# A change to a kernel

A Trainium2 kernel in raw Bass for eight cores. Each change is traced through the code before it is run; then its result is given, and at the end why.

## The inputs

From the reference program:

~~~python
kernel_name = 'mk_macaron_d1_jaxref_1024_ad44dd'
def setup_inputs(seed: int = 0):
    np.random.seed(seed)
    _w = jnp.asarray
    def _L0_attn_setup():
        import jax, jax.numpy as jnp
        import numpy as np
        EMBED_DIM = 1024
        NUM_HEADS = 16
        D_K = EMBED_DIM // NUM_HEADS
        MAX_LEN = 1024
        BATCH = 4
        SEQ = 1024
        key = jax.random.key(seed)
        ks = jax.random.split(key, 6)
        s = 1.0 / np.sqrt(EMBED_DIM)
        return {'x': jax.random.normal(ks[0], (BATCH, SEQ, EMBED_DIM), jnp.float32), 'Wq': jax.random.normal(ks[1], (EMBED_DIM, EMBED_DIM), jnp.float32) * s, 'bq': jnp.zeros((EMBED_DIM,), jnp.float32), 'Wk': jax.random.normal(ks[2], (EMBED_DIM, EMBED_DIM), jnp.float32) * s, 'bk': jnp.zeros((EMBED_DIM,), jnp.float32), 'Wv': jax.random.normal(ks[3], (EMBED_DIM, EMBED_DIM), jnp.float32) * s, 'bv': jnp.zeros((EMBED_DIM,), jnp.float32), 'Wo': jax.random.normal(ks[4], (EMBED_DIM, EMBED_DIM), jnp.float32) * s, 'bo': jnp.zeros((EMBED_DIM,), jnp.float32), 'rel_table': jax.random.normal(ks[5], (2 * MAX_LEN - 1, D_K), jnp.float32)}
    _L0_attn_in = _L0_attn_setup()
    def _L0_ffn_setup():
        import jax, jax.numpy as jnp
        import numpy as np
        DM = 1024
        NEXPERTS = 32
        EXPERTSETS = 4
        EXPERTSIZE = 32
        BATCH, SEQ = (4, 2048)
        key = jax.random.key(seed)
        k0, k1, k2, k3 = jax.random.split(key, 4)
        scale = 0.02
        x = jax.random.normal(k0, (BATCH, SEQ, DM), jnp.float32)
        controller = jax.random.normal(k1, (DM, NEXPERTS, EXPERTSETS), jnp.float32) * scale
        f1 = jax.random.normal(k2, (DM, NEXPERTS, EXPERTSETS, EXPERTSIZE), jnp.float32) * scale
        bias = jnp.zeros((NEXPERTS, EXPERTSETS, EXPERTSIZE), jnp.float32)
        f2 = jax.random.normal(k3, (NEXPERTS, EXPERTSETS, EXPERTSIZE, DM), jnp.float32) * scale
        return {'x': x, 'controller': controller, 'f1': f1, 'bias': bias, 'f2': f2}
    _L0_ffn_in = _L0_ffn_setup()
    _d = {
        "L0_attn_x": _L0_attn_in["x"],
        "L0_attn_Wq": _L0_attn_in["Wq"],
        "L0_attn_bq": _L0_attn_in["bq"],
        "L0_attn_Wk": _L0_attn_in["Wk"],
        "L0_attn_bk": _L0_attn_in["bk"],
        "L0_attn_Wv": _L0_attn_in["Wv"],
        "L0_attn_bv": _L0_attn_in["bv"],
        "L0_attn_Wo": _L0_attn_in["Wo"],
        "L0_attn_bo": _L0_attn_in["bo"],
        "L0_attn_rel_table": _L0_attn_in["rel_table"],
        "L0_ffn_controller": _L0_ffn_in["controller"],
        "L0_ffn_f1": _L0_ffn_in["f1"],
        "L0_ffn_bias": _L0_ffn_in["bias"],
        "L0_ffn_f2": _L0_ffn_in["f2"],
    }
    _x0 = _d["L0_attn_x"]
    _d["L0_attn_x"] = jax.random.normal(jax.random.fold_in(jax.random.key(seed), 1), (8, 2048, 1024), dtype=_x0.dtype)
    del _x0
    return _d
~~~

## The kernel

This version passes the check below. Parts that the changes do not touch are left out, as marked.

~~~python
import numpy as np
from contextlib import ExitStack
import concourse.bass as bass
import concourse.mybir as mybir
from concourse.bass_utils import run_bass_kernel_spmd
from concourse.ap import AP
F32 = mybir.dt.float32
AF = mybir.ActivationFunctionType
ALU = mybir.AluOpType
AX = mybir.AxisListType
S = 2048
DM = 1024
NPAIR = 8
NT = 16
NES = 128
TG = 32
FF = 32
NG = 64
QW = 2175
SCRW = 52736
class Bld:
    ENGS = ("sync", "gpsimd", "tensor", "vector", "scalar")
    def __init__(self, nc, stack):
        self.nc = nc
        self.stack = stack
        self.th = {e: [] for e in self.ENGS}
        self.sems = {}
        self.cnt = {}
    def sem(self, name):
        self.sems[name] = self.stack.enter_context(self.nc.semaphore(name))
        self.cnt[name] = 0
    def wait(self, eng, semname, val):
        if val is None or val <= 0:
            return
        s = self.sems[semname]
        self.th[eng].append(lambda e, s=s, v=val: e.wait_ge(s, v))
    def op(self, eng, fn, inc=None, n=1):
        if inc is None:
            self.th[eng].append(fn)
            return None
        self.cnt[inc] += n
        s = self.sems[inc]
        self.th[eng].append(lambda e, fn=fn, s=s, n=n: fn(e).then_inc(s, n))
        return self.cnt[inc]
    def dma(self, eng, out, in_, inc):
        return self.op(eng, lambda e, o=out, i=in_: e.dma_start(out=o, in_=i),
                       inc=inc, n=16)
def build_nc():
    nc = bass.Bass("TRN2", target_bir_lowering=False)
    x = nc.dram_tensor("x", [S, DM], F32, kind="ExternalInput").ap()
    wqt = nc.dram_tensor("wqt", [DM, DM], F32, kind="ExternalInput").ap()
    wkt = nc.dram_tensor("wkt", [DM, DM], F32, kind="ExternalInput").ap()
    wvt = nc.dram_tensor("wvt", [DM, DM], F32, kind="ExternalInput").ap()
    wot = nc.dram_tensor("wot", [DM, DM], F32, kind="ExternalInput").ap()
    bqs = nc.dram_tensor("bqs", [128, 8], F32, kind="ExternalInput").ap()
    bks = nc.dram_tensor("bks", [128, 8], F32, kind="ExternalInput").ap()
    bvrep = nc.dram_tensor("bvrep", [128, DM], F32, kind="ExternalInput").ap()
    borep = nc.dram_tensor("borep", [128, DM], F32, kind="ExternalInput").ap()
    gttd = nc.dram_tensor("gttd", [128, 2047], F32, kind="ExternalInput").ap()
    ctrlc = nc.dram_tensor("ctrlc", [128, 1024], F32, kind="ExternalInput").ap()
    f1p = nc.dram_tensor("f1p", [NES * FF, DM], F32, kind="ExternalInput").ap()
    f1bs = nc.dram_tensor("f1bs", [128, 32], F32, kind="ExternalInput").ap()
    f2r = nc.dram_tensor("f2r", [NES * FF, DM], F32, kind="ExternalInput").ap()
    identh = nc.dram_tensor("identh", [128, 128], F32, kind="ExternalInput").ap()
    maskh = nc.dram_tensor("maskh", [128, 128], F32, kind="ExternalInput").ap()
    tie4h = nc.dram_tensor("tie4h", [128, 128], F32, kind="ExternalInput").ap()
    out = nc.dram_tensor("out", [S, DM], F32, kind="ExternalOutput").ap()
    xs1 = nc.dram_tensor("xs1", [S, DM], F32).ap()
    xs2 = nc.dram_tensor("xs2", [S, DM], F32).ap()
    aofm = nc.dram_tensor("aofm", [DM, S], F32).ap()
    qsl = nc.dram_tensor("qsl", [3 * 256, QW], F32).ap()
    hts = nc.dram_tensor("hts", [4 * 128, 4096], F32).ap()
    itb = nc.dram_tensor("itb", [NES * NG, DM], F32).ap()
    with ExitStack() as stack:
        SCR = stack.enter_context(nc.sbuf_tensor("SCR", [128, SCRW], F32))
        IDENT = stack.enter_context(nc.sbuf_tensor("IDENT", [128, 128], F32))
        TIE4 = stack.enter_context(nc.sbuf_tensor("TIE4", [128, 128], F32))
        EPS = stack.enter_context(nc.sbuf_tensor("EPS", [128, 1], F32))
        PS = stack.enter_context(nc.psum_tensor("PS", [128, 4096], F32))
        b = Bld(nc, stack)
        DMA_SEMS = ("ld", "sx", "so", "sp", "fba", "fbb", "fbc",
                    "fbd", "qwa", "qwb", "qwc", "gra", "grb", "grc",
                    "iwa", "iwb", "iwc", "xta", "xtb",
                    "aow", "aox", "yxa", "yxb", "yxc", "yxd",
                    "ysa", "ysb", "ysc", "ysd", "lxa", "lxb", "lxc", "lxd", "wo", "af",
                    "rga", "rgb", "rgc", "rgd", "rha", "rhb", "rhc", "rhd",
                    "wka", "wva", "wqa", "hsa", "hsb", "hca", "hcb")
        for s_ in DMA_SEMS + ("gm", "pe", "ac", "ve"):
            b.sem(s_)
        def barrier(eng, skip):
            for s_ in DMA_SEMS + ("gm", "pe", "ac", "ve"):
                if s_ not in skip:
                    b.wait(eng, s_, b.cnt[s_])
        def scr(lo, hi, p0=0, p1=128):
            return SCR[p0:p1, lo:hi]
        BVR = 5120
        BQ = 7168
        BK = 7176
        STT = 7184
        XA = 7296
        HBASE = XA + 16384
        TAIL = HBASE + 16384
        b.dma("sync", SCR[:, BQ:BQ + 8], bqs[:, :], "ld")
        b.dma("sync", SCR[:, BK:BK + 8], bks[:, :], "ld")
        b.dma("sync", IDENT[:, :], identh[:, :], "ld")
        b.dma("sync", TIE4[:, :], tie4h[:, :], "ld")
        consts_ld = b.cnt["ld"]
        b.op("gpsimd", lambda e: e.memset(EPS[:, :], 1e-5), inc="gm", n=1)
        consts_gp = b.cnt["gm"]
        def ap(off, dims, p0=0, np_=128):
            return AP(SCR[:, :].tensor, p0 * SCRW + off, [[SCRW, np_]] + dims)
        def pap(off, dims, p0=0, np_=128):
            return AP(PS[:, :].tensor, PS[:, :].offset + p0 * 4096 + off,
                      [[4096, np_]] + dims)
        def wt(eng, *toks):
            for t in toks:
                if t is not None:
                    b.wait(eng, t[0], t[1])
        SEM = {"tensor": "pe", "scalar": "ac", "vector": "ve", "gpsimd": "gm"}
        def do(eng, fn, sig=True):
            if not sig:
                b.op(eng, fn)
                return None
            return (SEM[eng], b.op(eng, fn, inc=SEM[eng]))
        def dma(eng, out, in_, sem):
            return (sem, b.dma(eng, out, in_, sem))
        def mm(out, lhsT, rhs, start, stop, sig=False, tr=False):
            if tr:
                return do("tensor", lambda e: e.matmul(
                    out, lhsT, rhs, start=start, stop=stop,
                    is_transpose=True), sig)
            return do("tensor", lambda e: e.matmul(
                out, lhsT, rhs, start=start, stop=stop), sig)
        def emit_ln_tile(t, src, dst, ready, dst_free):
            SUM, SQ, MEAN, VAR, RSTD, SMALL = (STT, STT + 16, STT + 32,
                                               STT + 48, STT + 64, STT + 80)
            def st(base):
                return scr(base + t, base + t + 1)
            x_ap, h_ap = ap(src, [[1, 1024]]), ap(dst, [[1, 1024]])
            wt("scalar", ready, *dst_free)
            sq = do("scalar", lambda e: e.activation(
                h_ap, x_ap, AF.Square, accum_out=st(SQ)))
            wt("vector", ready)
            v = do("vector", lambda e: e.reduce_sum(st(SUM), x_ap, axis=AX.X))
            wt("vector", v)
            v = do("vector", lambda e: e.tensor_scalar(
                st(MEAN), st(SUM), 1.0 / DM, None, ALU.mult))
            wt("vector", v)
            v = do("vector", lambda e: e.tensor_tensor(
                st(SMALL), st(MEAN), st(MEAN), ALU.mult))
            wt("vector", v, sq)
            v = do("vector", lambda e: e.scalar_tensor_tensor(
                st(VAR), st(SQ), 1.0 / DM, st(SMALL), ALU.mult, ALU.subtract))
            wt("scalar", v)
            a = do("scalar", lambda e: e.activation(
                st(VAR), st(VAR), AF.Ln, bias=EPS[:, 0:1], scale=1.0))
            wt("scalar", a)
            a = do("scalar", lambda e: e.activation(
                st(RSTD), st(VAR), AF.Exp, scale=-0.5))
            wt("vector", a)
            return do("vector", lambda e: e.tensor_scalar(
                h_ap, x_ap, st(MEAN), st(RSTD), ALU.subtract, ALU.mult))
        def emit_ffn(src_hbm, attn=None, dst_hbm=None):
            PT, PRM, LG, BDM, BD, RM = 0, 2048, 4096, 4096, 4608, 4864
            W1 = [TAIL + 2048 * i for i in range(4)]
            W2 = [TAIL + 2048 * i + 1024 for i in range(4)]
            ITS = (5120, TAIL + 8192, TAIL + 10240)
            FB, MASK = TAIL + 12288, TAIL + 12320
            SUM, SQ, MEAN, VAR, RSTD, SMALL = (STT, STT + 16, STT + 32,
                                               STT + 48, STT + 64, STT + 80)
            if attn is None:
                D, H, G = XA, HBASE, 4
                CT, HFM = 5120, TAIL + 8192
            else:
                D, H, G = HBASE, XA, 2
                CT, HFM, BO = TAIL + 10240, TAIL + 8192, TAIL + 11264
                XT = (TAIL, TAIL + 1024)
            for eng in Bld.ENGS:
                barrier(eng, () if attn is None or eng in ("sync", "gpsimd")
                        else ("aow", "aox"))
            WSEM = ("fba", "fbb", "fbc", "fbd")
            w_ld = {}
            w_rd = {}
            def load_weights(c):
                if c >= 32:
                    return
                k = c % 4
                if c >= 4:
                    wt("sync", w_rd[c - 4])
                dma("sync", ap(W1[k], [[1, 1024]]),
                    f1p[128 * c:128 * (c + 1), :], WSEM[k])
                w_ld[c] = dma("sync", ap(W2[k], [[1, 1024]]),
                              f2r[128 * c:128 * (c + 1), :], WSEM[k])
            x_ld = []
            LXS = ("lxa", "lxb", "lxc", "lxd")
            if attn is None:
                ct_ld = dma("sync", ap(CT, [[1, 1024]]), ctrlc[:, :], "ld")
                for ch in range(4):
                    x_ld.append(dma(
                        "sync", ap(D + 4096 * ch, [[DM, 4], [1, DM]]),
                        AP(src_hbm.tensor, src_hbm.offset + 512 * DM * ch,
                           [[DM, 128], [128 * DM, 4], [1, DM]]), LXS[ch]))
            else:
                a_ld = []
                def load_ao(part):
                    for m in range(4, 8):
                        tok = dma("sync",
                                  ap(attn["aof"] + 2048 * m + 512 * part,
                                     [[1, 512]]),
                                  AP(aofm.tensor, 128 * m * S + 512 * part,
                                     [[S, 128], [1, 512]]), LXS[part])
                    a_ld.append(tok)
                load_ao(0)
                for t in range(2):
                    x_ld.append(dma("sync", ap(XT[t], [[1, 1024]]),
                                    src_hbm[128 * t:128 * (t + 1), :],
                                    ("xta", "xtb")[t]))
                bo_ld = dma("sync", ap(BO, [[1, 1024]]), borep[:, :], "sx")
                ct_ld = dma("sync", ap(CT, [[1, 1024]]), ctrlc[:, :], "ld")
                for part in range(1, 4):
                    load_ao(part)
            dma("sync", ap(FB, [[1, 32]]), f1bs[:, :], "ld")
            mk_ld = dma("sync", ap(MASK, [[1, 128]]), maskh[:, :], "ld")
            if attn is None:
                for c in range(4):
                    load_weights(c)
            else:
                ct_ld = mk_ld
            npair, pair_free = [0], [None, None, None]
            nsing, sing_free = [0], [(), ()]
            def next_pair():
                k = npair[0] % 3
                npair[0] += 1
                return k
            def next_single():
                k = nsing[0] % 2
                nsing[0] += 1
                return k
            zero = do("vector", lambda e: e.memset(ap(BD, [[1, 256]]), 0.0))
            sum_t, sq_t, h_t = {}, {}, {}
            def emit_sums(ch):
                wt("vector", x_ld[ch])
                sum_t[ch] = do("vector", lambda e: e.reduce_sum(
                    scr(SUM + 4 * ch, SUM + 4 * ch + 4),
                    ap(D + 4096 * ch, [[DM, 4], [1, DM]]), axis=AX.X))
                wt("scalar", x_ld[ch])
                for t in range(4 * ch, 4 * ch + 4):
                    sq_t[ch] = do("scalar", lambda e, t=t: e.activation(
                        ap(H + 1024 * t, [[1, 1024]]),
                        ap(D + 1024 * t, [[1, 1024]]), AF.Square,
                        accum_out=scr(SQ + t, SQ + t + 1)))
            def emit_h(ch):
                def st(base):
                    return scr(base + 4 * ch, base + 4 * ch + 4)
                wt("vector", sum_t[ch])
                v = do("vector", lambda e: e.tensor_scalar(
                    st(MEAN), st(SUM), 1.0 / DM, None, ALU.mult))
                wt("vector", v)
                v = do("vector", lambda e: e.tensor_tensor(
                    st(SMALL), st(MEAN), st(MEAN), ALU.mult))
                wt("vector", v, sq_t[ch])
                v = do("vector", lambda e: e.scalar_tensor_tensor(
                    st(VAR), st(SQ), 1.0 / DM, st(SMALL),
                    ALU.mult, ALU.subtract))
                wt("scalar", v)
                a = do("scalar", lambda e: e.activation(
                    st(VAR), st(VAR), AF.Ln, bias=EPS[:, 0:1], scale=1.0))
                wt("scalar", a)
                a = do("scalar", lambda e: e.activation(
                    st(RSTD), st(VAR), AF.Exp, scale=-0.5))
                wt("vector", a)
                for t in range(4 * ch, 4 * ch + 4):
                    h_t[t] = do("vector", lambda e, t=t: e.tensor_scalar(
                        ap(H + 1024 * t, [[1, 1024]]),
                        ap(D + 1024 * t, [[1, 1024]]),
                        scr(MEAN + t, MEAN + t + 1),
                        scr(RSTD + t, RSTD + t + 1),
                        ALU.subtract, ALU.mult))
            hfm_t, lg_t, prm_t, pt_t = {}, {}, {}, {}
            def emit_tr(t):
                k = next_pair()
                wt("tensor", h_t[t], pair_free[k])
                for m in range(8):
                    tok = mm(PS[:, 1024 * k + 128 * m:
                                1024 * k + 128 * (m + 1)],
                             ap(H + 1024 * t + 128 * m, [[1, 128]]),
                             IDENT[:, :], True, True, sig=(m == 7), tr=True)
                dst = ap(HFM + 128 * (t % G), [[128 * G, 8], [1, 128]])
                src = PS[:, 1024 * k:1024 * (k + 1)]
                before = lg_t.get(t // G - 1)
                if t % 4 == 3:
                    wt("vector", tok, before)
                    hfm_t[t] = do("vector", lambda e: e.tensor_copy(dst, src))
                else:
                    wt("scalar", tok, before)
                    hfm_t[t] = do("scalar", lambda e: e.activation(
                        dst, src, AF.Copy, scale=1.0))
                pair_free[k] = hfm_t[t]
            def emit_logits(ch):
                k = next_single()
                wt("tensor", ct_ld, *sing_free[k],
                   *(hfm_t[t] for t in range(G * ch, G * ch + G)))
                bank, w = 3072 + 512 * k, 128 * G
                for m in range(8):
                    lg_t[ch] = mm(PS[:, bank:bank + w],
                                  ap(CT + 128 * m, [[1, 128]]),
                                  ap(HFM + w * m, [[1, w]]),
                                  m == 0, m == 7, sig=(m == 7))
                wt("vector", lg_t[ch], prm_t.get(ch - 1))
                v = do("vector", lambda e: e.tensor_tensor(
                    ap(LG, [[1, w]]), PS[:, bank:bank + w],
                    AP(TIE4[:, :].tensor, 0, [[128, 128], [0, G], [1, 128]]),
                    ALU.add))
                sing_free[k] = (v,)
                wt("vector", v)
                v = do("vector", lambda e: e.reduce_max(
                    ap(RM, [[1, 4 * G]]), ap(LG, [[32, 4 * G], [1, 32]]),
                    axis=AX.X))
                wt("vector", v)
                if attn is not None and ch == 0:
                    wt("vector", *attn["ao"])
                prm_t[ch] = do("vector", lambda e: e.tensor_tensor(
                    ap(PRM + w * ch, [[32, 4 * G], [1, 32]]),
                    ap(LG, [[32, 4 * G], [1, 32]]),
                    ap(RM, [[1, 4 * G], [0, 32]]), ALU.is_equal))
            def emit_pt(ch):
                k = next_single()
                bank, w = 3072 + 512 * k, 128 * G
                wt("tensor", prm_t[ch], *sing_free[k])
                for i in range(G):
                    tok = mm(PS[:, bank + 128 * i:bank + 128 * (i + 1)],
                             ap(PRM + w * ch + 128 * i, [[1, 128]]),
                             IDENT[:, :], True, True, sig=(i == G - 1), tr=True)
                wt("scalar", tok)
                pt_t[ch] = do("scalar", lambda e: e.activation(
                    ap(PT + w * ch, [[1, w]]), PS[:, bank:bank + w],
                    AF.Copy, scale=1.0))
                sing_free[k] = (pt_t[ch],)
            if attn is None:
                emit_sums(0)
                emit_sums(1)
                emit_h(0)
                for ch in range(4):
                    for t in range(4 * ch, 4 * ch + 4):
                        emit_tr(t)
                    if ch + 2 < 4:
                        emit_sums(ch + 2)
                    if ch + 1 < 4:
                        emit_h(ch + 1)
                    if ch >= 1:
                        emit_pt(ch - 1)
                    emit_logits(ch)
                emit_pt(3)
            else:
                WO, AOF = attn["wo"], attn["aof"]
                st_tok = [None] * NT
                def after(t):
                    if t % 2 == 0 and t >= 2:
                        emit_logits(t // 2 - 1)
                    if t < NT:
                        emit_tr(t)
                    if t % 2 == 1 and t >= 3:
                        emit_pt(t // 2 - 1)
                o_k, o_t = {}, {}
                def emit_o(t, ms):
                    if ms[0] == 0:
                        o_k[t] = next_pair()
                        wt("tensor", pair_free[o_k[t]])
                    if ms[-1] == 7 and t % 4 == 0:
                        wt("tensor", a_ld[t // 4])
                    for nb in range(2):
                        bank = 1024 * o_k[t] + 512 * nb
                        for m in ms:
                            o_t[t] = mm(PS[:, bank:bank + 512],
                                        ap(AOF + 2048 * m + 128 * t,
                                           [[1, 128]]),
                                        ap(WO[m] + 512 * nb, [[1, 512]]),
                                        m == 0, m == 7,
                                        sig=(nb == 1 and m == 7))
                emit_o(0, range(4))
                emit_o(1, range(4))
                for t in range(NT):
                    emit_o(t, range(8) if t >= 2 else range(4, 8))
                    k, tok = o_k[t], o_t[t]
                    xo = ap(XT[t % 2], [[1, 1024]])
                    wt("vector", tok, x_ld[t], bo_ld)
                    y = do("vector", lambda e, xo=xo, k=k: e.tensor_tensor(
                        xo, PS[:, 1024 * k:1024 * (k + 1)], xo, ALU.add))
                    pair_free[k] = y
                    wt("vector", y)
                    y = do("vector", lambda e, xo=xo: e.tensor_tensor(
                        xo, xo, ap(BO, [[1, 1024]]), ALU.add))
                    wt("sync", y)
                    st_tok[t] = dma("sync", dst_hbm[128 * t:128 * (t + 1), :],
                                    xo, ("so", "sp")[t % 2])
                    h_t[t] = emit_ln_tile(t, XT[t % 2], H + 1024 * t, y, ())
                    if t + 2 < NT:
                        wt("sync", st_tok[t], h_t[t])
                        x_ld.append(dma(
                            "sync", xo, src_hbm[128 * (t + 2):128 * (t + 3), :],
                            ("xta", "xtb")[t % 2]))
                    if t >= 1:
                        after(t - 1)
                after(NT - 1)
                after(NT)
                emit_pt(NT // 2 - 1)
            if attn is not None:
                wt("sync", ("pe", b.cnt["pe"]), *st_tok[NT - 2:])
                for c in range(4):
                    load_weights(c)
            bdm_t, bdm_free = {}, {}
            d_t = {}
            def emit_bdm(eg, t):
                i = 16 * eg + t
                if i == 0:
                    wt("vector", mk_ld, prm_t[NT // G - 1])
                wt("vector", pt_t[t // G], bdm_free.get(i - 4))
                bdm_t[i] = do("vector", lambda e: e.tensor_tensor(
                    ap(BDM + 128 * (i % 4), [[32, 4], [1, 32]]),
                    ap(PT + 128 * t + 32 * eg, [[0, 4], [1, 32]]),
                    ap(MASK, [[32, 4], [1, 32]]), ALU.mult))
            def emit_dispatch(eg, t):
                i = 16 * eg + t
                k = next_pair()
                wt("tensor", h_t[15] if i == 0 else None, bdm_t[i],
                   pair_free[k])
                for m in range(8):
                    tok = mm(PS[:, 1024 * k + 128 * m:1024 * k + 128 * (m + 1)],
                             ap(H + 1024 * t + 128 * m, [[1, 128]]),
                             ap(BDM + 128 * (i % 4), [[1, 128]]),
                             True, True, sig=(m == 7))
                bdm_free[i] = tok
                dst = ap(D + 128 * t, [[2048, 8], [1, 128]])
                src = PS[:, 1024 * k:1024 * (k + 1)]
                if t % 2 == 0:
                    wt("scalar", tok)
                    d_t[i] = do("scalar", lambda e: e.activation(
                        dst, src, AF.Copy, scale=1.0))
                else:
                    wt("vector", tok)
                    d_t[i] = do("vector", lambda e: e.tensor_copy(dst, src))
                pair_free[k] = d_t[i]
            bd_t, bd_free = {}, {}
            it_st = {}
            ITSEM = ("iwa", "iwb", "iwc")
            def emit_f1(c):
                eg, cl = c // 8, c % 8
                k = next_single()
                bank = 3072 + 512 * k
                if cl == 0:
                    wt("tensor", d_t[16 * eg + 14], d_t[16 * eg + 15])
                wt("tensor", w_ld[c], *sing_free[k])
                w1 = W1[c % 4]
                for m in range(8):
                    for half in range(2):
                        tok = mm(pap(bank, [[1, 128]], 64 * half, 64),
                                 ap(w1 + 128 * m + 64 * half, [[1, 64]]),
                                 ap(D + 2048 * m + 4 * cl + 2 * half,
                                    [[32, 64], [1, 2]]),
                                 m == 0, m == 7, sig=(m == 7 and half == 1))
                bd = BD + 128 * (c % 2)
                bd_t[c] = []
                for e4 in range(4):
                    dst = ap(bd + 64 * (e4 % 2), [[1, 64]], 32 * e4, 32)
                    src = pap(bank + e4 % 2, [[2, 64]], 32 * e4, 32)
                    bias = scr(FB + c, FB + c + 1, 32 * e4, 32 * e4 + 32)
                    if e4 < 2:
                        wt("scalar", tok, bd_free.get(c - 2),
                           zero if c < 2 else None)
                        a = do("scalar", lambda e, dst=dst, src=src, bias=bias:
                               e.activation(dst, src, AF.Relu, bias=bias,
                                            scale=1.0))
                    else:
                        wt("vector", tok, bd_free.get(c - 2))
                        a = do("vector", lambda e, dst=dst, src=src, bias=bias:
                               e.tensor_scalar(dst, src, bias, 0.0,
                                               ALU.add, ALU.max))
                    bd_t[c].append(a)
                sing_free[k] = (bd_t[c][1], bd_t[c][3])
            def emit_f2(c):
                its = ITS[c % 3]
                wt("tensor", bd_t[c][1], bd_t[c][3])
                evs = []
                for nb in range(2):
                    k = next_pair()
                    wt("tensor", pair_free[k])
                    for half in range(2):
                        tok = mm(PS[:, 1024 * k + 512 * half:
                                    1024 * k + 512 * (half + 1)],
                                 ap(BD + 128 * (c % 2), [[1, 128]],
                                    64 * half, 64),
                                 ap(W2[c % 4] + 512 * nb, [[1, 512]],
                                    64 * half, 64),
                                 True, True, sig=(half == 1))
                    eng = "vector" if nb == 0 else "scalar"
                    wt(eng, tok, it_st.get(c - 3))
                    dst = ap(its + 512 * nb, [[1024, 2], [1, 512]])
                    src = PS[:, 1024 * k:1024 * (k + 1)]
                    if nb == 0:
                        ev = do("vector", lambda e, dst=dst, src=src:
                                e.tensor_copy(dst, src))
                    else:
                        ev = do("scalar", lambda e, dst=dst, src=src:
                                e.activation(dst, src, AF.Copy, scale=1.0))
                    pair_free[k] = ev
                    evs.append(ev)
                bd_free[c] = tok
                w_rd[c] = tok
                load_weights(c + 4)
                wt("gpsimd", *evs)
                it_st[c] = dma(
                    "gpsimd",
                    AP(itb.tensor, 4 * c * NG * DM,
                       [[DM, 128], [128 * DM, 2], [1, DM]]),
                    ap(its, [[1024, 2], [1, 1024]]), ITSEM[c % 3])
            for eg in range(4):
                emit_bdm(eg, 0)
                emit_bdm(eg, 1)
                for t in range(NT):
                    if t + 2 < NT:
                        emit_bdm(eg, t + 2)
                    emit_dispatch(eg, t)
                    if t == 1 and eg > 0:
                        emit_f2(8 * eg - 1)
                for cl in range(8):
                    c = 8 * eg + cl
                    emit_f1(c)
                    if cl > 0:
                        emit_f2(c - 1)
            emit_f2(31)
            return dict(last=(w_rd[31], it_st[29], it_st[30], it_st[31]),
                        next_pair=next_pair, pair_free=pair_free)
        def emit_combine(ffn, src_hbm, dst_hbm, IT, XT, per_tile=None):
            PRM = 2048
            NI, NX = len(IT), len(XT)
            ISEM = ("rga", "rgb", "rgc", "rgd", "rha", "rhb", "rhc", "rhd")
            XSEM = ("yxa", "yxb", "yxc", "yxd")
            SSEM = ("ysa", "ysb", "ysc", "ysd")
            next_pair, pair_free = ffn["next_pair"], ffn["pair_free"]
            wt("sync", *ffn["last"])
            wt("gpsimd", *ffn["last"])
            i_ld, x2_ld, c_t, s_t, used = {}, {}, {}, {}, {}
            def load_it(t):
                if t >= NT:
                    return
                wt("sync", c_t.get(t - NI))
                i_ld[t] = dma("sync", ap(IT[t % NI], [[1, 4096]]),
                              AP(itb.tensor, 4 * t * DM,
                                 [[NG * DM, 128], [1, 4096]]), ISEM[t % NI])
            def load_x(t):
                if t >= NT:
                    return
                wt("gpsimd", s_t.get(t - NX), *used.get(t - NX, ()))
                x2_ld[t] = dma("gpsimd", ap(XT[t % NX], [[1, 1024]]),
                               src_hbm[128 * t:128 * (t + 1), :], XSEM[t % NX])
            for t in range(NI - 1):
                load_it(t)
# ... lines 558 to 585 left out
        def emit_attn(ffn, in_hbm, src_hbm):
            NEG = -3.0e38
            GT, AOT = 0, 2048
            PTE, PTO = HBASE + 8192, (HBASE + 14336, HBASE + 15360)
            WQ, WK, WV = 6144, 46208, 47232
            SR = (XA, XA + 4096, XA + 8192)
            QT = (XA + 12288, HBASE + 12288)
            KT = (TAIL + 2048, XA + 14336)
            VT = (TAIL + 4096, TAIL)
            QS = (TAIL + 8192, TAIL + 9472, TAIL + 10752)
            WO = [TAIL + 2048 + 1024 * i for i in range(6)] + [5120, 6144]
            AOF = HBASE
            LAST = 16 * (NPAIR - 1)
            MX, NM, ZZ, BQS = STT, STT + 16, STT + 32, STT + 96
            RZ, RB = TAIL + 12032, TAIL + 12288
            NIT = 16 * NPAIR
            BK_Q, BK_C, BK_T, BK_PV, BK_PJ = 0, 1024, 2048, 3072, 3584
            HX = (TAIL, TAIL + 1024)
            next_pair, pair_free = ffn["next_pair"], ffn["pair_free"]
            wt("sync", *ffn["last"])
            def load_w(src, off, p, sem):
                return dma("sync", ap(off, [[128, 8], [1, 128]]),
                           AP(src.tensor, 128 * p,
                              [[DM, 128], [128 * DM, 8], [1, 128]]), sem)
            w_k = load_w(wkt, WK, 0, "wka")
            w_v = load_w(wvt, WV, 0, "wva")
            w_q = load_w(wqt, WQ, 0, "wqa")
            bv_ld = dma("sync", ap(BVR, [[1, 1024]]), bvrep[:, :], "sx")
            wt("vector", bv_ld)
            bq_tok = do("vector", lambda e: e.tensor_scalar(
# ... lines 616 to 660 left out
            def load_chunk(nb, done):
                new, sem = (nb + 2) % 4, ("hca", "hcb")[nb % 2]
                hbuf[new] = hbuf[nb]
                h_ready[new] = (sem, b.cnt[sem] + 64)
                def part(i, base=hbuf[nb]):
                    if i == 0:
                        wt("sync", done, hs_tok["a"], hs_tok["b"])
                    dma("sync", ap(base + 1024 * i, [[1, 1024]]),
                        hts[128 * new:128 * (new + 1),
                            1024 * i:1024 * (i + 1)], sem)
                loads.extend(lambda i=i: part(i) for i in range(4))
# ... lines 672 to 674 left out
                    def piece(part=part):
                        tok = proj_qk_piece(p, KT[p % 2], WK, BK, 1.0,
                                            state["wk"], nb, part)
                        if tok:
                            state["k"][p % 2] = state["pj"]
                        if tok and last:
                            wt("sync", tok)
                            state["wk"] = load_w(wkt, WK, p + 1, "wka")
                    yield piece
                for c in range(4 * nb, 4 * nb + 4):
                    def piece(c=c):
                        tok = proj_v_piece(p, c)
                        state["v"][p % 2] = state["pj"]
                        if c % 4 == 3 and last:
                            wt("sync", tok)
                            state["wv"] = load_w(wvt, WV, p + 1, "wva")
                    yield piece
                for part in range(4):
                    def piece(part=part):
                        tok = proj_qk_piece(p, QT[p % 2], WQ, BQS, 0.125,
                                            state["wq"], nb, part)
                        if tok:
                            state["q"][p % 2][nb] = state["pj"]
                        if tok and last:
                            wt("sync", tok)
                            state["wq"] = load_w(wqt, WQ, p + 1, "wqa")
                        if tok and p > 0 and j < 2:
                            load_chunk(nb, tok)
                    yield piece
            def order(p):
                return (2, 3, 0, 1) if p > 0 and p % 2 == 0 else (0, 1, 2, 3)
            def window(q):
                if q <= 7:
                    return 0, 1151 + 128 * q, 896 - 128 * q
                return 128 * q - 896, 3071 - 128 * q, 0
            def qr_chunks(q):
# ... lines 711 to 714 left out
                if q <= 7:
                    for i in range(k):
                        wd = 512 if i < k - 1 else rem
                        out.append((o0 + 512 * i, wd, g0 + 512 * i, i == k - 1))
                else:
                    out.append((o0, rem, g0, True))
                    for i in range(k - 1):
                        out.append((o0 + rem + 512 * i, 512,
                                    g0 + rem + 512 * i, False))
                return out
# ... lines 725 to 730 left out
            QSSEM = ("qwa", "qwb", "qwc")
            def emit_qr(n, ci, ahead=False):
# ... lines 733 to 747 left out
                def evict():
# ... lines 749 to 773 left out
                    qs_free[slot] = dma(
# ... lines 775 to 777 left out
                        ap(QS[slot], [[640, 2], [1, wdd]]), QSSEM[slot])
                    wr_tok.setdefault(n, []).append(qs_free[slot])
                return evict
            def band(q):
                lo = max(0, 128 * (q - 8))
                hi = min(S, 128 * (q + 9))
                return lo, hi
            RDSEM = ("gra", "grb", "grc")
            def emit_rd(n):
                q = n % 16
                lo, hi = band(q)
                wt("gpsimd", *wr_tok[n])
                if n >= 3:
                    wt("gpsimd", t_done[n - 3])
                rd_tok[n] = dma(
                    "gpsimd",
                    ap(SR[n % 3] + lo, [[2048, 2], [1, hi - lo]]),
                    AP(qsl.tensor, (n % 3) * 256 * QW + 127 + lo,
                       [[QW - 1, 128], [128 * QW, 2], [1, hi - lo]]),
                    RDSEM[n % 3])
            c_free = [None, None]
            sc_tok = {}
            def sr(n, off, dims, h=None):
                if h is None:
                    return ap(SR[n % 3] + off, [[2048, 2]] + dims)
                return ap(SR[n % 3] + 2048 * h + off, dims)
            def emit_content(n, step):
# ... lines 805 to 816 left out
                if j0 < lo:
                    parts.append((j0, min(j1, lo), lo))
                if j1 > hi:
                    parts.append((max(j0, hi), j1, hi - 1))
                if max(j0, lo) < min(j1, hi):
                    parts.append((max(j0, lo), min(j1, hi), None))
                wt("vector", tok, rd_tok[n])
                add = None
# ... lines 825 to 839 left out
                def largest():
                    wt("vector", add)
                    return do("vector", lambda e: e.reduce_max(
                        ap(MX + 8 * (n % 2) + step, [[4, 2]]),
                        sr(n, j0, [[1, 512]]), axis=AX.X))
# ... lines 845 to 864 left out
            def emit_recip(n):
                zc = ZZ + 4 * (n % 2)
                wt("vector", p_tok[(n, 1)])
                r = do("vector", lambda e: e.reciprocal(
                    ap(zc + 2, [[1, 2]]), ap(zc, [[1, 2]])))
                wt("vector", r)
                z_tok[n] = do("vector", lambda e: e.tensor_copy(
                    ap(RB, [[64, 2], [1, 64]]), ap(zc + 2, [[1, 2], [0, 64]])))
            def emit_rz(n):
                wt("tensor", z_tok[n], pv_free[0], rz_tok[0])
                rz = BK_PV + 256 + 128 * (n % 2)
                tok = mm(PS[:, rz:rz + 128], ap(RB, [[1, 128]]),
                         IDENT[:, :], True, True, sig=True, tr=True)
                rz_ps[0] = tok
            def evict_rz(n):
                rz = BK_PV + 256 + 128 * (n % 2)
                wt("scalar", rz_ps[0], pv_free[0])
                rz_tok[0] = do("scalar", lambda e: e.activation(
                    ap(RZ + 128 * (n % 2), [[1, 128]]), PS[:, rz:rz + 128],
                    AF.Copy, scale=1.0))
# ... lines 885 to 956 left out
            def store_chunk(nb, which):
                wt("gpsimd", h_ready[nb])
                hs_tok[which] = dma(
                    "gpsimd", hts[128 * nb:128 * (nb + 1), :],
                    ap(HBASE + 4096 * nb, [[1, 4096]]), "hs" + which)
# ... lines 962 to 983 left out
            def per_tile(t, src, y):
                if t >= 1:
                    emit_h_tr(t - 1)
                hx_t[t] = emit_ln_tile(t, src, HX[t % 2], y,
                                       (tr_t.get(t - 2),))
                for _ in range(4):
                    if todo:
                        todo.pop(0)()
                return (hx_t[t],)
            gt_ld = dma("sync", ap(GT, [[1, 2047]]), gttd[:, :], "ld")
            stores, read = emit_combine(
                ffn, in_hbm, src_hbm, SR, [4096, XA + 14336, XA + 15360],
                per_tile)
            wt("gpsimd", read)
# ... lines 998 to 1011 left out
            def prefetch(i):
# ... lines 1013 to 1015 left out
                if i < 16:
                    m, part = i // 4, i % 4
                    dma("scalar", ap(AOF + 2048 * m + 512 * part, [[1, 512]]),
                        AP(aofm.tensor, 128 * m * S + 512 * part,
                           [[S, 128], [1, 512]]), "af")
                elif i < 32:
                    m, part = (i - 16) // 2, i % 2
                    dma("scalar", ap(WO[m] + 512 * part, [[1, 512]]),
                        AP(wot.tensor, 128 * m * DM + 512 * part,
                           [[DM, 128], [1, 512]]), "wo")
            queue = []
            for n in range(NIT):
# ... lines 1028 to 1074 left out
            for g in range(4):
# ... lines 1076 to 1078 left out
                emit_pv(NIT - 1, g)
            return dict(wo=WO, aof=AOF, ao=list(ao_tok))
        for eng in ("vector", "scalar", "tensor", "gpsimd"):
            b.wait(eng, "ld", consts_ld)
        ffn = emit_ffn(x)
        attn = emit_attn(ffn, x, xs1)
        ffn = emit_ffn(xs1, attn, xs2)
        emit_combine(ffn, xs2, out,
                     [XA + 4096 * i for i in range(8)],
                     [TAIL + 1024 * i for i in range(4)])
        for s_ in ("so", "sp", "ysa", "ysb", "ysc", "ysd"):
            b.wait("sync", s_, b.cnt[s_])
        with nc.Block() as block:
            @block.sync
            def _(sync):
                for f in b.th["sync"]:
                    f(sync)
            @block.gpsimd
            def _(gpsimd):
                for f in b.th["gpsimd"]:
                    f(gpsimd)
            @block.tensor
            def _(tensor):
                for f in b.th["tensor"]:
                    f(tensor)
            @block.vector
            def _(vector):
                for f in b.th["vector"]:
                    f(vector)
            @block.scalar
            def _(scalar):
                for f in b.th["scalar"]:
                    f(scalar)
    return nc
def _host_prep(inputs):
# ... lines 1114 to 1125 left out
    ctrl = np.asarray(inputs["L0_ffn_controller"]).reshape(DM, NES)
    g["ctrlc"] = ctrl.reshape(8, 128, NES).transpose(1, 0, 2).reshape(128, 1024)
    f1 = np.asarray(inputs["L0_ffn_f1"]).reshape(8, 128, 32, 128)
    g["f1p"] = f1.transpose(2, 1, 0, 3).reshape(NES * FF, DM)
# ... lines 1130 to 1134 left out
    g["tie4h"] = np.broadcast_to(np.tile(tie, 4), (128, 128))
# ... lines 1136 to 1138 left out
def kernel(**inputs):
    xfull = np.ascontiguousarray(np.asarray(inputs["L0_attn_x"], dtype=np.float32))
    shards = [np.ascontiguousarray(xfull[i]) for i in range(8)]
    shared = _host_prep(inputs)
    nc = build_nc()
    in_maps = [dict(shared, x=shards[i]) for i in range(8)]
    res = run_bass_kernel_spmd(nc, in_maps, core_ids=list(range(8)))
    outs = [np.asarray(r["out"]) for r in res.results]
    return np.stack(outs, axis=0).astype(np.float32)
~~~

## The check

Each version is built for the chip and then run in the instruction-level simulator with its race detector on. The run must end, and the outputs must be finite and agree with the reference within bounds. A version can fail by a data race, a semaphore race, a deadlock, NaN or inf, wrong values, a read of memory that it has not written, or a refusal by the build. The simulator fills memory that was never written with NaN and refuses most reads of bytes that still belong to an earlier tile. The race detector takes semaphore waits and drains, with what follows from them, as order. Queue order serves between TensorE's matmuls and transposes, except in the row-tile case below; on another engine it does not order a compute instruction's write after an earlier compute instruction's read, whatever the distance. It also counts as data races, when nothing orders them, two engines on one PSUM bank and 32-partition quadrant, reads included; two matmuls from different row tiles of one tiling mode into one bank and quadrant; and two Pool instructions in which different Q7 cores both read or both write the same 16 partitions, the cores being counted from each operand's start partition. A wait on an engine's compute instruction covers its earlier compute instructions. Most reads of SBUF or PSUM bytes last written under another tensor's name are refused, padding included.

## Change 1, to the kernel above

~~~diff
--- before.py
+++ after.py
@@ -82,7 +82,8 @@
                     "fbd", "qwa", "qwb", "qwc", "gra", "grb", "grc",
                     "iwa", "iwb", "iwc", "xta", "xtb",
                     "aow", "aox", "yxa", "yxb", "yxc", "yxd",
-                    "ysa", "ysb", "ysc", "ysd", "lxa", "lxb", "lxc", "lxd", "wo", "af",
+                    "ysa", "ysb", "ysc", "ysd", "lxa", "lxb", "lxc", "lxd",
+                    "lxe", "lxf", "lxg", "wo", "af",
                     "rga", "rgb", "rgc", "rgd", "rha", "rhb", "rhc", "rhd",
                     "wka", "wva", "wqa", "hsa", "hsb", "hca", "hcb")
         for s_ in DMA_SEMS + ("gm", "pe", "ac", "ve"):
@@ -194,8 +195,12 @@
             x_ld = []
             LXS = ("lxa", "lxb", "lxc", "lxd")
             if attn is None:
+                x0_ld = [dma("sync", ap(D + 1024 * t, [[1, 1024]]),
+                             src_hbm[128 * t:128 * (t + 1), :],
+                             ("lxa", "lxe", "lxf", "lxg")[t]) for t in range(4)]
                 ct_ld = dma("sync", ap(CT, [[1, 1024]]), ctrlc[:, :], "ld")
-                for ch in range(4):
+                x_ld.append(None)
+                for ch in range(1, 4):
                     x_ld.append(dma(
                         "sync", ap(D + 4096 * ch, [[DM, 4], [1, DM]]),
                         AP(src_hbm.tensor, src_hbm.offset + 512 * DM * ch,
@@ -337,12 +342,15 @@
                     AF.Copy, scale=1.0))
                 sing_free[k] = (pt_t[ch],)
             if attn is None:
-                emit_sums(0)
+                for t in range(4):
+                    h_t[t] = emit_ln_tile(t, D + 1024 * t, H + 1024 * t,
+                                          x0_ld[t], ())
+                    emit_tr(t)
                 emit_sums(1)
-                emit_h(0)
                 for ch in range(4):
                     for t in range(4 * ch, 4 * ch + 4):
-                        emit_tr(t)
+                        if t >= 4:
+                            emit_tr(t)
                     if ch + 2 < 4:
                         emit_sums(ch + 2)
                     if ch + 1 < 4:
~~~

### Trace

**Step 1. The diff, hunk by hunk.**
- Hunk 1: adds DMA semaphores `lxe`, `lxf`, `lxg` to `DMA_SEMS`, so also to `barrier`.
- Hunk 2 (`attn is None`): four DMAs load token tiles 0..3 into `D + 1024*t` on `lxa`, `lxe`, `lxf`, `lxg`. `ct_ld` now follows them. `x_ld[0]` is `None`; chunks 1..3 stay on `lxb`, `lxc`, `lxd`.
- Hunk 3: `emit_sums(0)` and `emit_h(0)` go. For t = 0..3, `emit_ln_tile(t, D + 1024*t, H + 1024*t, x0_ld[t], ())` is followed by `emit_tr(t)`. The main loop runs `emit_tr` only for t >= 4. Touched: stat columns STT.., `H`, PSUM pairs 0..2, `HFM`, semaphores `ve`, `ac`, `pe`.

**Step 2. New semaphores.** 53 DMA semaphores plus 4 compute ones were expected here; counting the old list gives 50 names, so 53 + 4 = 57, below the 256 on the core, of which some are reserved. The first `barrier` sees counts of 0 on the new three, and `wait` skips `val <= 0`. The second FFN's barrier waits for 16 on each, the full count of one DMA. Each new semaphore carries one DMA in the whole program.

**Step 3. `lxa`.** Before, it carried one chunk DMA in the first FFN; now it carries tile 0 alone, token `("lxa", 16)`. In the second FFN `load_ao(0)` adds four DMAs after the barrier, and `a_ld[0]` is the total 16 + 64 = 80. The value 16 is waited for only before those four are issued, since sync passes the barrier on `ve`, `ac` first. No wait can be met by a different increment.

**Step 4. Load addresses.** XA = 7296, D = XA. Tile t goes to 7296 + 1024t, from rows 128t..128t+127. The old chunk access `[[DM,128],[128*DM,4],[1,DM]]` put row 128i + p at partition p, offset 1024i. Tile 3: rows 384..511 at 10368..11391; chunk 1 starts at 11392. Same layout, no overlap. Nothing wrote this region earlier.

**Step 5. `ct_ld` on `ld`.** Four constant loads give 64; sync's barrier waits for 64 before `ct_ld`, token 80. Then `f1bs` (96) and `mk_ld` (112) are issued on the same semaphore with no wait between. Question: can `wt("tensor", ct_ld, ...)` at 80 be met by the `f1bs` or mask increments? The Trainium skill, page "DMA: Bandwidth & Descriptors", warns that two DMAs in flight on one semaphore can fill each other's count. The sequence of `ld` increments and this wait are the same before and after. What can change is whether TensorE already holds a stronger order at `emit_logits(0)`. In the first FFN the wait on `mk_ld` occurs only in `emit_bdm`, after all logits, in both versions; no removed line waited on `ld` above 64. The diff only moves the CT load after the four tile-0..3 loads, ahead of chunks 1..3, with all on other semaphores. So the order known at that wait is unchanged in content; the risk is inherited, not increased, and stays a residual doubt.

**Step 6. `x_ld[0] = None`.** `emit_sums(ch)` is now called for 1 (explicit), 2 (ch = 0), 3 (ch = 1). `emit_h` is called for 1, 2, 3, using `sum_t`, `sq_t` of those chunks. Nothing indexes `sum_t[0]` or `sq_t[0]`. `h_t[0..3]` come from `emit_ln_tile`.

**Step 7. Waits removed with `emit_sums(0)`/`emit_h(0)`.** Vector and scalar waits on `x_ld[0]`, and the chain ve/ac. `emit_ln_tile` has `wt("scalar", ready, ...)` and `wt("vector", ready)` per tile. EPS: written by gpsimd `memset` on `gm`; the barrier makes scalar wait `gm >= 1` before the `Ln`. IDENT: tensor waits `ld >= 64` at the top.

**Step 8. `emit_ln_tile`, t = 0.** Columns: SUM 7184, SQ 7200, MEAN 7216, VAR 7232, RSTD 7248, SMALL 7264, each + t.
- Scalar `Square` writes H tile 0 and SQ+0 (ac = 1). Vector `reduce_sum` reads x (ve = 2, after `zero` = 1). Both only read D, in SBUF.
- MEAN waits ve 2; SMALL waits ve 3; VAR waits ve 4 and `sq`.
- `Ln` waits ve 5; `Exp` waits ac 2; the final `tensor_scalar` waits ac 3.
Question: the final vector write to H tile 0 against the scalar `Square` write there? `wt("vector", v, sq)` precedes it, and so does `wt("vector", a)`. MEAN's read is covered by the earlier `wt("vector", v)`. Ordered. Operands are SBUF, starting at partition 0.

**Step 9. Tiles 1..3 and chunk 1.** Each t uses its own column in every stat; SMALL+3 = 7267. Chunk 1 uses columns 4..7, chunk 3 columns 12..15, ending at SMALL+15 = 7279 < XA. `dst_free = ()` is enough, since H = 23680.. has no earlier user in the first FFN. The mean and variance formulas match `emit_h`; `reduce_sum` over `[[1,1024]]` with `AX.X` yields one column.

**Step 10. `emit_tr`, PSUM pairs.** `next_pair` gives k = 0, 1, 2, 0 for t = 0..3, then t = 4 gets k = 1, and t = 15 gets k = 0: the same sequence as before.
- t = 0: tensor waits `h_t[0]` (ve 6), writes banks 0–1; scalar waits `tok` (pe 1), copies to HFM + 0; `pair_free[0]` is that copy.
- t = 3: `wt("tensor", h_t[t], pair_free[k])` holds the write to banks 0–1 until the scalar copy of t = 0 ends; vector copies after `tok`.
- t = 4: waits `h_t[4]` and `hfm_t[1]`.
No two engines meet on one bank unguarded.

**Step 11. Python order for t >= 4.** At ch = 0 the inner loop emits nothing; then `emit_sums(2)`, `emit_h(1)`, `emit_logits(0)`, which reads `hfm_t[0..3]`, all set. At ch = 1, `emit_tr(4)` finds `h_t[4]` and `before = lg_t.get(0)`, which guards the HFM overwrite (scalar for t = 4..6, vector for t = 7). For t = 0..3, `lg_t.get(-1)` is `None`, correct for a first write.

**Step 12. Deadlock.** Every token waited on is returned by an instruction emitted earlier in Python order, and each queue keeps that order. Scalar: Square0, Ln0, Exp0, copy0 (needs pe 1, which needs ve 6, which needs Exp0), Square1. Vector t = 1 VAR needs Square1, after copy0: a chain, no cycle. `h_ready`-style forward tokens are not added.

**Step 13. Later overwrite of D tiles 0..3.** `emit_dispatch` writes `D + 128t + 2048m`. Readers of x there: Square (scalar), `reduce_sum` and the final `tensor_scalar` (vector). At i = 0 tensor waits `h_t[15]`, which covers all earlier vector work and, through the `Exp` wait, the scalar Squares; the evicting engine waits `tok`. The DMA writes are ordered through the same chain. `emit_combine` reloads x from DRAM; its loop body is left out.

**Step 14. Forecast.** No certain fault appears. The riskiest new access is the t = 3 transpose into banks 0–1 and the vector write over the scalar's H tile; `wt("tensor", h_t[t], pair_free[k])` and `wt("vector", v, sq)` close them. The shared `ld` wait of step 5 is a small remaining doubt. The version is expected to pass.

Verdict before the run: it passes the check (chance of passing: 92 in 100).

### Result

The version failed with a semaphore race.

~~~text
SemaphoreRace: PE (I-2830) waits for semaphore $100 ld >= 80, which can be met by SP (I-56) (incremented it to 80) and also by SP (I-61) (incremented it to 112): on hardware the wait may pass after either.
~~~

## Trying a fix

PE I-2830 is the `ct_ld` wait in `emit_logits(0)`. The four constants bring `ld` to 64, the CT load (I-56) to 80, `f1bs` to 96 and the mask (I-61) to 112. These last three have no wait between them, so increments of later loads can fill the 80 before CT has landed. Earlier, chunk 0 was issued after CT on the same queue. TensorE reached this wait through `h_t`, behind `x_ld[0]`, and each DMA engine's strongly ordered increment for chunk 0 followed its CT increment. Placing all `x0_ld` loads before `ct_ld` removed that proof, which step 5 called unchanged. A repair can make the wait count only CT. A separate semaphore does so and keeps the tile loads first; moving CT back would undo that.

~~~diff
--- before.py
+++ after.py
@@ -84,5 +84,5 @@
                     "aow", "aox", "yxa", "yxb", "yxc", "yxd",
                     "ysa", "ysb", "ysc", "ysd", "lxa", "lxb", "lxc", "lxd",
-                    "lxe", "lxf", "lxg", "wo", "af",
+                    "lxe", "lxf", "lxg", "ctl", "wo", "af",
                     "rga", "rgb", "rgc", "rgd", "rha", "rhb", "rhc", "rhd",
                     "wka", "wva", "wqa", "hsa", "hsb", "hca", "hcb")
@@ -199,5 +199,5 @@
                              src_hbm[128 * t:128 * (t + 1), :],
                              ("lxa", "lxe", "lxf", "lxg")[t]) for t in range(4)]
-                ct_ld = dma("sync", ap(CT, [[1, 1024]]), ctrlc[:, :], "ld")
+                ct_ld = dma("sync", ap(CT, [[1, 1024]]), ctrlc[:, :], "ctl")
                 x_ld.append(None)
                 for ch in range(1, 4):
~~~

`ctl` carries one DMA, so the wait for 16 can be met by CT alone. The mask token becomes 96 and still counts the constants, `f1bs` and the mask; later `ld` tokens come from the running count. The second FFN keeps its combined `mk_ld` wait, and its barrier covers `ctl`. One more semaphore stays below the 256 on the core, of which some are reserved. The remaining risk is another order that the old chunk-0 load supplied silently; each other load's printed wait counts its whole group. Chance of passing: 93 in 100.

The patched version passed the check.

The run confirms that a wait which only CT can meet removes the race; it was not run on a chip. The patch cures the fault, keeps the tile loads first and gives up no overlap. Chunk 1 still follows CT, but the waits on it in `emit_sums(1)` now come after the copies that `emit_logits(0)` waits for, so they give TensorE no order there. No other printed place needs mending.

## Why change 1 failed

For a wait for at least a count that the waiting engine does not already know to be reached, an uncounted DMA increment is safe only when ordered after the wait or after the counted increments. The Trainium skill, "DMA: Bandwidth & Descriptors", warns of this for DMAs in flight together. Before the change, `h_t[0]` followed both `lxa` and `lxb`, issued after CT; likely either protected the wait. On a chip the logits matmuls could read a partly loaded CT (not run).

The trace in hindsight. Step 5 named the right wait and the right warning, then closed with "the order known at that wait is unchanged in content; the risk is inherited, not increased". It looked only for removed waits on `ld` and assumed that the position of the CT load among DMAs on other semaphores did not matter. Listing the DMA semaphores behind `h_t[0..3]` in both versions would have shown that `lxa` and `lxb`, issued after CT, were replaced by four tokens issued before it. Step 7 listed the dropped wait on `x_ld[0]` but checked it only for `x`, and did not note that `h_t[0]` no longer follows the `lxb` wait. Step 14 ranked the unclosed step 5 below accesses that explicit waits close. Step 3 is wrong that 16 on `lxa` is waited for only before `load_ao(0)` is issued: the second FFN's `barrier` makes every engine wait for 16 on `lxa`, and sync does not wait for the other engines to pass theirs. Each engine already knows of that DMA by then, so the message does not concern it. The counts in steps 2, 3, 8 and 10 hold on recount.

To carry over. When a change reorders DMAs on a queue or moves compute ahead of a load's wait, recheck every wait whose value is below the total of the DMAs that can be in flight on its semaphore. List, before and after, whether the waiting engine still knows of a completed DMA issued after the one it needs.
